# A change to a kernel

A Trainium2 kernel in Tile for eight cores. Each change is traced through the code before it is run; then its result is given, and at the end why.

## The inputs

From the reference program:

~~~python
kernel_name = 'mk_seq_postln_d1_jaxref_r8_093476'
_drawn_inputs = setup_float32
def setup_float32(seed: int=0):
    np.random.seed(seed)
    _w = jnp.asarray
    def _L0_attn_setup():
        import jax, jax.numpy as jnp
        import numpy as np
        HIDDEN = 256
        HEADS = 16
        HEAD_DIM = HIDDEN // HEADS
        NEG = -10000000000.0
        key = jax.random.key(0)
        k1, k2, k3 = jax.random.split(key, 3)
        x = jax.random.normal(k1, (2, 256, HIDDEN), dtype=jnp.float32)
        w_qkv = jax.random.normal(k2, (HIDDEN, 3 * HIDDEN), dtype=jnp.float32) / np.sqrt(HIDDEN)
        w_out = jax.random.normal(k3, (HIDDEN, HIDDEN), dtype=jnp.float32) / np.sqrt(HIDDEN)
        return {'x': x, 'w_qkv': w_qkv, 'w_out': w_out}
    _L0_attn_in = _L0_attn_setup()
    def _L0_ffn_setup():
        import jax, jax.numpy as jnp
        import numpy as np
        NUM_EXPERTS = 32
        TOP_K = 4
        HIDDEN = 256
        INTER = 96
        key = jax.random.key(0)
        k1, k2, k3, k4 = jax.random.split(key, 4)
        hidden_states = jax.random.normal(k1, (4, 64, HIDDEN), dtype=jnp.float32)
        gate = jax.random.normal(k2, (HIDDEN, NUM_EXPERTS), dtype=jnp.float32) * 0.02
        gate_up_proj = jax.random.normal(k3, (NUM_EXPERTS, HIDDEN, 2 * INTER), dtype=jnp.float32) * 0.02
        down_proj = jax.random.normal(k4, (NUM_EXPERTS, INTER, HIDDEN), dtype=jnp.float32) * 0.02
        return {'hidden_states': hidden_states, 'gate': gate, 'gate_up_proj': gate_up_proj, 'down_proj': down_proj}
    _L0_ffn_in = _L0_ffn_setup()
    _d = {'L0_attn_x': _L0_attn_in['x'], 'L0_attn_w_qkv': _L0_attn_in['w_qkv'], 'L0_attn_w_out': _L0_attn_in['w_out'], 'L0_ffn_gate': _L0_ffn_in['gate'], 'L0_ffn_gate_up_proj': _L0_ffn_in['gate_up_proj'], 'L0_ffn_down_proj': _L0_ffn_in['down_proj']}
    _x0 = _d['L0_attn_x']
    _d['L0_attn_x'] = jax.random.normal(jax.random.fold_in(jax.random.key(0), 1), (4, 512, 256), dtype=_x0.dtype)
    del _x0
    return _d
def setup_float32(seed=0):
    import zlib
    import numpy as np
    out = dict(_drawn_inputs(seed))
    spreads = {}
    factors = {'L0_ffn_gate': 8.0, 'L0_ffn_gate_up_proj': 8.0, 'L0_ffn_down_proj': 8.0}
    for name, (base, spread) in spreads.items():
        noise = np.random.default_rng([zlib.crc32(name.encode()), seed]).standard_normal(out[name].shape)
        drawn = base * np.exp(spread * noise) if base else spread * noise
        out[name] = jnp.asarray(drawn.astype(out[name].dtype))
    for name, factor in factors.items():
        out[name] = (out[name] * factor).astype(out[name].dtype)
    return out
def setup_inputs():
    return {k: jnp.asarray(v).astype(jnp.bfloat16) for k, v in setup_float32(0).items()}
~~~

## The kernel

This version passes the check below. Lines that stand in the diff are not repeated here, as marked.

~~~python
import contextlib
import ml_dtypes
import numpy as np
from concourse import bass, mybir
from concourse.masks import make_identity
from concourse.libnrt import (
    PhysicalAddress,
    get_dma_mask_from_physical,
    logical_to_physical_core_id,
)
FP32 = mybir.dt.float32
BF16 = mybir.dt.bfloat16
I32 = mybir.dt.int32
AF = mybir.ActivationFunctionType
ALU = mybir.AluOpType
AX = mybir.AxisListType
NORM_LIMIT = 39000.0
def input_shard_spec():
    return {"L0_attn_x": (("core_a", "core_b"), None, None)}
NEG = -1e30
def mask_table():
    t = np.zeros((2, 128, 384), np.float32)
    k = np.arange(128)
    r = np.arange(64)
    for p in range(2):
        m = np.where(k[:, None] <= 2 * r[None, :] + p, 0.0, NEG)
        t[p, :, 0:64] = m
        t[p, :, 64:128] = m
        for b2 in range(2):
            for kk in range(2):
                if kk < b2:
                    ok = np.ones((64, 128), bool)
                elif kk == b2:
                    ok = k[None, :] <= 2 * r[:, None] + p
                else:
                    ok = np.zeros((64, 128), bool)
                t[p, 64 * b2:64 * b2 + 64, 128 + 128 * kk:256 + 128 * kk] = np.where(ok, 0.0, NEG)
    return t.astype(ml_dtypes.bfloat16)
def gather_route(arm):
    rank = arm.logical % 8
    base = arm.logical - rank
    def phys(r):
        return logical_to_physical_core_id(base + r, arm.node_id_4, trn_type="TRN2")
    lead = phys(0)
    masks = [get_dma_mask_from_physical(phys(r), lead) for r in range(8)]
    return rank, PhysicalAddress.from_phys(lead, node_id=arm.node_id_4), masks
def kernel(tc, ins, outs):
    nc = tc.nc
    x_d = ins["L0_attn_x"]
    wqkv_d = ins["L0_attn_w_qkv"]
    wout_d = ins["L0_attn_w_out"]
    gate_d = ins["L0_ffn_gate"]
    gup_d = ins["L0_ffn_gate_up_proj"]
    dwn_d = ins["L0_ffn_down_proj"]
    out = outs[0]
    mask_d = nc.inline_tensor(mask_table())
    with contextlib.ExitStack() as st:
        cp = st.enter_context(tc.sbuf_pool(name="const", bufs=1))
        wk = st.enter_context(tc.sbuf_pool(name="work", bufs=2))
        hp = st.enter_context(tc.sbuf_pool(name="hwork", bufs=8))
        big = st.enter_context(tc.psum_pool(name="big", bufs=3))
        accp = st.enter_context(tc.psum_pool(name="accp", bufs=1))
        miscp = st.enter_context(tc.psum_pool(name="miscp", bufs=1))
        wqkvr = wqkv_d.rearrange("(p c) n -> p c n", c=2)
        xr = x_d[0].rearrange("(t p) h -> p t h", p=128)
# ... lines 66 to 79 stand in the diff
        x_loc = cp.tile([128, 2, 256], BF16, name="x_loc")
        xq = x_d[0].rearrange("(t i q) h -> q i t h", q=2, i=128)
        wgu = []
        dwn = cp.tile([128, 8, 3, 256], BF16, name="dwn")
        def load_experts(q):
            w = cp.tile([128, 2, 2, 8, 96], BF16, name=f"wgu{q}")
            for c in range(2):
                for gu in range(2):
                    nc.sync.dma_start(out=w[:, c, gu],
                                      in_=gup_d[8 * q:8 * q + 8, c::2, 96 * gu:96 * gu + 96].rearrange("e p f -> p e f"))
            wgu.append(w)
            nc.sync.dma_start(
                out=dwn[:, 2 * q:2 * q + 2],
                in_=dwn_d[8 * q:8 * q + 8].rearrange("(g a) (b j) d -> (a b) g j d", a=4, j=3),
            )
        nc.sync.dma_start(out=wout[:], in_=wout_d.rearrange("(p c) n -> p c n", c=2))
        nc.sync.dma_start(out=x_loc[:], in_=xq[bass.ds(par, 1)])
        nc.sync.dma_start(out=gate[:], in_=gate_d.rearrange("(p c) n -> p c n", c=2))
        for q in range(4):
            load_experts(q)
        warm = cp.tile([128, 512], BF16, name="warm")
        nc.vector.memset(warm[:], 0.0)
        ident = cp.tile([128, 128], BF16, name="ident")
        make_identity(nc, ident[:])
        wqk = cp.tile([128, 2, 2, 16, 32], BF16, name="wqk")
        nc.gpsimd.memset(wqk[:, :, 1, :, 16:32], 0.0)
        nc.vector.memset(wqk[:, :, 0, :, 16:32], 0.0)
        kones = cp.tile([128, 1], FP32, name="kones")
        nc.vector.reduce_sum(out=kones[:], in_=ident[:].rearrange("p (j d) -> p j d", d=32)[:, :, 16:17], axis=AX.XY)
        kfix = cp.tile([128, 1], FP32, name="kfix")
        nc.vector.tensor_scalar(out=kfix[:], in0=kones[:], scalar1=1e38, scalar2=-1e38, op0=ALU.mult, op1=ALU.add)
        nc.vector.tensor_tensor(out=kfix[:], in0=kfix[:], in1=kones[:], op=ALU.add)
        blk = cp.tile([128, 4], BF16, name="blk")
        with nc.allow_low_precision("sums of one entry"):
            nc.vector.reduce_sum(out=blk[:], in_=ident[:].rearrange("p (j d) -> p j d", d=32), axis=AX.X)
        mhalf = cp.tile([128, 1], FP32, name="mhalf")
        nc.vector.memset(mhalf[:], -0.5)
        P_A = cp.tile([128, 16, 256], BF16, name="P_A")
        P_B = cp.tile([128, 16, 512], BF16, name="P_B")
        V = cp.tile([128, 4, 16, 17], BF16, name="V")
        nc.gpsimd.memset(V[:, :, :, 16:17], 1.0)
        nc.gpsimd.memset(P_A[:, :, 0:64], 0.0)
        nc.gpsimd.memset(P_B[:, :, 0:64], 0.0)
        e4 = cp.tile([128, 32], BF16, name="e4")
        with nc.allow_low_precision("sums of one entry"):
            nc.vector.reduce_sum(out=e4[:], in_=ident[:].rearrange("p (k e) -> p e k", k=4), axis=AX.X)
        E128 = cp.tile([128, 32, 32], BF16, name="E128")
        nc.gpsimd.tensor_copy(out=E128[:], in_=e4[:, :, None].to_broadcast([128, 32, 32]))
        iota = cp.tile([128, 4, 32], mybir.dt.uint32, name="iota")
# ... lines 129 to 249 stand in the diff
                mx = fp.tile([128, 16], FP32, name="mx")
                m2 = fp.tile([128, 2], FP32, name="m2")
                sm = fp.tile([128, 2, 256], FP32, name="sm")
                for g in range(4):
                    for jp in range(2):
                        ps = big.tile([128, 2, 512], FP32, name="big")
                        for jj in range(2):
                            j = 2 * jp + jj
                            rows = slice(32 * j, 32 * j + 32)
                            nc.tensor.matmul(ps[:, jj, 0:128 * nk], lhsT=qT[rows, g, 128 * t:128 * t + 128],
                                             rhs=kT[rows, g, 0:128 * nk], start=True, stop=True, tile_position=(32 * j, 0))
                        h0 = 4 * g + 2 * jp
                        nc.vector.tensor_tensor(out=sm[:], in0=ps[:, :, 128 * nk - 256:128 * nk],
                                                in1=cmask[:, None, :].to_broadcast([128, 2, 256]), op=ALU.add)
                        nc.vector.reduce_max(out=mx[:, h0:h0 + 2], in_=sm[:], axis=AX.X)
                        if t:
                            nc.vector.reduce_max(out=m2[:], in_=ps[:, :, 0:256], axis=AX.X)
                            nc.vector.tensor_tensor(out=mx[:, h0:h0 + 2], in0=mx[:, h0:h0 + 2], in1=m2[:], op=ALU.max)
                nc.vector.tensor_scalar(out=kT[:], in0=kT[:], scalar1=kfix[:], scalar2=None, op0=ALU.max)
                nm = fp.tile([128, 16, 32], BF16, name="nm")
                nc.vector.memset(nm[:], 0.0)
                nc.vector.tensor_scalar(out=nm[:, :, 16:17], in0=mx[:, :, None], scalar1=-1.0, scalar2=None, op0=ALU.mult)
                pn = miscp.tile([128, 4, 128], BF16, name="misc")
                for g in range(4):
# ... lines 274 to 306 stand in the diff
            ve = wk.tile([128, 1], FP32, name="ve")
# ... lines 308 to 392 stand in the diff
        def gather(t):
            for arm in tc.SwitchCoreId([mybir.EngineType.Pool, mybir.EngineType.SP], n=256):
                rank, lead, masks = gather_route(arm)
                tcc.remote_dma(every[:, t, rank, :], mine[:, t, :], remote_sem=tcc.sems[t],
                               pid=lead.pnc, routing_id=lead.rid, dma_engine_mask=masks[rank])
                if rank == 0:
# ... lines 399 to 430 stand in the diff
~~~

## The check

Each version is built for the chip and then run in the instruction-level simulator with its race detector on. The run must end, and the outputs must be finite and agree with the reference within bounds. A version can fail by a data race, a semaphore race, a deadlock, NaN or inf, wrong values, a read of memory that it has not written, or a refusal by the build. The simulator fills memory that was never written with NaN and refuses most reads of bytes that still belong to an earlier tile. Tile gives a tile its slot at its first write; tiles of one tag take their slots in the order in which the code first writes them, while other ready work may be reordered; a deadlock over slots is found when the kernel is built.

## Change 1, to the kernel above

~~~diff
--- before.py
+++ after.py
@@ -66,14 +66,14 @@
         wqk_raw = cp.tile([128, 2, 2, 256], BF16, name="wqk_raw")
         x_sb = cp.tile([128, 4, 256], BF16, name="x_sb")
         wv = cp.tile([128, 2, 256], BF16, name="wv")
-        nc.sync.dma_start(out=wqk_raw[:, :, 1], in_=wqkvr[:, :, 256:512])
-        nc.scalar.dma_start(out=x_sb[:, 0:2], in_=xr[:, 0:2])
+        nc.sync.dma_start(out=x_sb[:, 0:2], in_=xr[:, 0:2])
+        nc.scalar.dma_start(out=wqk_raw[:, :, 1], in_=wqkvr[:, :, 256:512])
         nc.sync.dma_start(out=wqk_raw[:, :, 0], in_=wqkvr[:, :, 0:256])
         nc.scalar.dma_start(out=x_sb[:, 2:4], in_=xr[:, 2:4])
+        nc.sync.dma_start(out=wv[:], in_=wqkvr[:, :, 512:768])
         par = nc.sync.partition_id() % 2
         mask_all = cp.tile([128, 384], BF16, name="mask")
         nc.sync.dma_start(out=mask_all[:], in_=mask_d[bass.ds(par, 1), :, :])
-        nc.sync.dma_start(out=wv[:], in_=wqkvr[:, :, 512:768])
         cmask = mask_all[:, 128:384]
         gate = cp.tile([128, 2, 32], BF16, name="gate")
         wout = cp.tile([128, 2, 256], BF16, name="wout")
@@ -129,121 +129,118 @@
         nc.gpsimd.iota(iota[:], pattern=[[0, 4], [1, 32]], base=0, channel_multiplier=0)
         econ = cp.tile([128, 4], FP32, name="econ")
         nc.gpsimd.memset(econ[:], float(np.e))
-        pw = miscp.tile([128, 512], FP32, name="misc")
-        for i in range(6):
-            nc.tensor.matmul(pw[:], lhsT=warm[:, 0:128], rhs=warm[:], start=True, stop=True)
-        nc.vector.tensor_copy(out=wqk[:, :, 1, :, 0:16], in_=wqk_raw[:, :, 1].rearrange("p c (h d) -> p c h d", d=16))
-        nc.scalar.copy(out=wqk[:, :, 0, :, 0:16], in_=wqk_raw[:, :, 0].rearrange("p c (h d) -> p c h d", d=16))
         ppar = nc.tensor.partition_id() % 2
         xT = cp.tile([128, 2, 512], BF16, name="xT")
         kT = cp.tile([128, 4, 512], BF16, name="kT")
         qT = cp.tile([128, 4, 256], BF16, name="qT")
-        def project(hf):
-            pt = big.tile([128, 2, 1024], BF16, name="big")
+        mine = cp.tile([128, 2, 256], BF16, name="mine")
+        def keep_warm(ap, n=1):
+            for _ in range(n):
+                nc.tensor.matmul(ap, lhsT=warm[:, 0:128], rhs=warm[:, 0:ap.free_size()], start=True, stop=True)
+        def xh(hf):
+            return xT[:, :, 256 * hf:256 * hf + 256]
+        def transpose_x(hf, n):
+            pt = miscp.tile([128, 1024], BF16, name="misc")
+            if n:
+                keep_warm(pt[:].bitcast(FP32), n)
             for c in range(2):
                 for t in range(2):
-                    nc.tensor.transpose(pt[:, 0, 256 * c + 128 * t:256 * c + 128 * t + 128], x_sb[:, 2 * hf + t, c::2], ident[:])
-            xh = xT[:, :, 256 * hf:256 * hf + 256]
-            nc.vector.tensor_copy(out=xh, in_=pt[:, 0, 0:512].rearrange("p (c n) -> p c n", c=2))
+                    nc.tensor.transpose(pt[:, 256 * c + 128 * t:256 * c + 128 * t + 128], x_sb[:, 2 * hf + t, c::2], ident[:])
+            nc.vector.tensor_copy(out=xh(hf), in_=pt[:, 0:512].rearrange("p (c n) -> p c n", c=2))
+        def project(hf, gp, n, q_eng):
             pk = big.tile([128, 2, 512], FP32, name="big")
-            pk4 = pk[:].rearrange("p b (g n) -> p (b g) n", g=2)
-            for g in range(4):
+            if n:
+                keep_warm(pk[:, 0, :], n)
+            g0 = 2 * gp
+            for s in range(2):
                 for c in range(2):
-                    nc.tensor.matmul(pk4[:, g, :], lhsT=wqk[:, c, 1, 4 * g:4 * g + 4, :], rhs=xh[:, c, :],
-                                     start=(c == 0), stop=(c == 1))
-            kh = kT[:, :, 256 * hf:256 * hf + 256]
-            if hf == 0:
-                nc.vector.tensor_copy(out=kh[:, 0:2], in_=pk4[:, 0:2])
-                nc.scalar.copy(out=kh[:, 2:4], in_=pk4[:, 2:4])
+                    nc.tensor.matmul(pk[:, 0, 256 * s:256 * s + 256], lhsT=wqk[:, c, 1, 4 * (g0 + s):4 * (g0 + s) + 4, :],
+                                     rhs=xh(hf)[:, c, :], start=(c == 0), stop=(c == 1))
+            nc.vector.tensor_copy(out=kT[:, g0:g0 + 2, 256 * hf:256 * hf + 256],
+                                  in_=pk[:, 0, :].rearrange("p (g n) -> p g n", g=2))
+            for s in range(2):
+                for c in range(2):
+                    rhs = xh(hf)[:, c, :].rearrange("p (i q) -> p q i", q=2)[:, bass.ds(ppar, 1), :]
+                    nc.tensor.matmul(pk[:, 1, 128 * s:128 * s + 128], lhsT=wqk[:, c, 0, 4 * (g0 + s):4 * (g0 + s) + 4, :],
+                                     rhs=rhs, start=(c == 0), stop=(c == 1))
+            q_out = qT[:, g0:g0 + 2, 128 * hf:128 * hf + 128]
+            q_in = pk[:, 1, 0:256].rearrange("p (g n) -> p g n", g=2)
+            if q_eng == "act":
+                nc.scalar.copy(out=q_out, in_=q_in)
             else:
-                nc.vector.tensor_copy(out=kh, in_=pk4)
-            pq = big.tile([128, 2, 512], FP32, name="big")
-            pq4 = pq[:, 0, :].rearrange("p (g n) -> p g n", g=4)
-            for g in range(4):
-                for c in range(2):
-                    rhs = xh[:, c, :].rearrange("p (i q) -> p q i", q=2)[:, bass.ds(ppar, 1), :]
-                    nc.tensor.matmul(pq4[:, g, :], lhsT=wqk[:, c, 0, 4 * g:4 * g + 4, :], rhs=rhs,
-                                     start=(c == 0), stop=(c == 1))
-            qh = qT[:, :, 128 * hf:128 * hf + 128]
-            if hf == 0:
-                nc.scalar.copy(out=qh, in_=pq4)
-            else:
-                nc.vector.tensor_copy(out=qh, in_=pq4)
+                nc.vector.tensor_copy(out=q_out, in_=q_in)
+        def project_v(hf):
+            pvt = accp.tile([128, 512], FP32, name="acc")
             for t in range(2):
                 for c in range(2):
-                    nc.tensor.matmul(pq[:, 1, 256 * t:256 * t + 256], lhsT=xh[:, c, 128 * t:128 * t + 128], rhs=wv[:, c, :],
+                    nc.tensor.matmul(pvt[:, 256 * t:256 * t + 256], lhsT=xh(hf)[:, c, 128 * t:128 * t + 128], rhs=wv[:, c, :],
                                      start=(c == 0), stop=(c == 1))
-            nc.vector.tensor_copy(out=V[:, 2 * hf:2 * hf + 2, :, 0:16],
-                                  in_=pq[:, 1, :].rearrange("p (t h d) -> p t h d", t=2, d=16))
-        flags = cp.tile([1, 2], I32, name="flags")
-        mnorm = cp.tile([128, 2, 2], BF16, name="mnorm")
-        pm_sb = cp.tile([1, 2, 2], FP32, name="pm_sb")
-        def norms(hf):
-            ks = wk.tile([128, 4, 256], BF16, name="ks")
-            qs = wk.tile([128, 4, 128], BF16, name="qs")
+            nc.vector.tensor_copy(out=V[:, 2 * hf:2 * hf + 2, :, 0:16], in_=pvt[:].rearrange("p (t h d) -> p t h d", t=2, d=16))
+        flags = cp.tile([1, 1], I32, name="flags")
+        ks = cp.tile([128, 2, 4, 256], BF16, name="ks")
+        qs = cp.tile([128, 2, 4, 128], BF16, name="qs")
+        def squares(hf):
             kh = kT[:, :, 256 * hf:256 * hf + 256]
             qh = qT[:, :, 128 * hf:128 * hf + 128]
-            nc.gpsimd.tensor_tensor(out=ks[:], in0=kh, in1=kh, op=ALU.mult)
-            nc.gpsimd.tensor_tensor(out=qs[:], in0=qh, in1=qh, op=ALU.mult)
-            pn = miscp.tile([128, 12, 4], FP32, name="misc")
-            for g in range(4):
-                for t in range(2):
-                    nc.tensor.matmul(pn[:, 2 * g + t, :], lhsT=ks[:, g, 128 * t:128 * t + 128], rhs=blk[:], start=True, stop=True)
-                nc.tensor.matmul(pn[:, 8 + g, :], lhsT=qs[:, g, :], rhs=blk[:], start=True, stop=True)
+            nc.gpsimd.tensor_tensor(out=ks[:, hf], in0=kh, in1=kh, op=ALU.mult)
+            nc.gpsimd.tensor_tensor(out=qs[:, hf], in0=qh, in1=qh, op=ALU.mult)
+        def norms_1():
+            pn = miscp.tile([128, 24, 4], FP32, name="misc")
+            for hf in range(2):
+                for g in range(4):
+                    for t in range(2):
+                        nc.tensor.matmul(pn[:, 8 * hf + 2 * g + t, :], lhsT=ks[:, hf, g, 128 * t:128 * t + 128], rhs=blk[:], start=True, stop=True)
+                    nc.tensor.matmul(pn[:, 16 + 4 * hf + g, :], lhsT=qs[:, hf, g, :], rhs=blk[:], start=True, stop=True)
+            mnorm = wk.tile([128, 2], BF16, name="mnorm")
             with nc.allow_low_precision("a bound with a margin"):
-                nc.vector.reduce_max(out=mnorm[:, hf, 0:1], in_=pn[:, 0:8, :], axis=AX.XY)
-                nc.vector.reduce_max(out=mnorm[:, hf, 1:2], in_=pn[:, 8:12, :], axis=AX.XY)
-            if hf:
-                nc.vector.tensor_tensor(out=mnorm[:, 1, 0:1], in0=mnorm[:, 1, 0:1], in1=mnorm[:, 0, 0:1], op=ALU.max)
+                nc.vector.reduce_max(out=mnorm[:, 0:1], in_=pn[:, 0:16, :], axis=AX.XY)
+                nc.vector.reduce_max(out=mnorm[:, 1:2], in_=pn[:, 16:24, :], axis=AX.XY)
+            return mnorm
+        def norms_2(mnorm):
             pt = miscp.tile([1, 2, 128], FP32, name="misc")
             for i in range(2):
-                nc.tensor.matmul(pt[0:1, i, :], lhsT=mnorm[:, hf, i:i + 1], rhs=ident[:], start=True, stop=True)
-            nc.vector.reduce_max(out=pm_sb[:, hf, :], in_=pt[:], axis=AX.X)
-            nc.vector.tensor_scalar(out=flags[:, hf:hf + 1], in0=pm_sb[:, hf, 0:1], scalar1=pm_sb[:, hf, 1:2],
+                nc.tensor.matmul(pt[0:1, i, :], lhsT=mnorm[:, i:i + 1], rhs=ident[:], start=True, stop=True)
+            pm = wk.tile([1, 2], FP32, name="pm")
+            nc.vector.reduce_max(out=pm[:], in_=pt[:], axis=AX.X)
+            nc.vector.tensor_scalar(out=flags[:], in0=pm[:, 0:1], scalar1=pm[:, 1:2],
                                     scalar2=NORM_LIMIT, op0=ALU.mult, op1=ALU.is_gt)
-        mine = cp.tile([128, 2, 256], BF16, name="mine")
-        def scores_A():
-            for gp in range(2):
-                for jp in range(2):
-                    ps = big.tile([128, 2, 512], FP32, name="big")
+        def scores_A(gp, jp):
+            ps = big.tile([128, 2, 512], FP32, name="big")
+            for jj in range(2):
+                nc.tensor.matmul(ps[:, jj, 0:384].rearrange("p (s k) -> p s k", s=2)[:, :, 0:128], lhsT=ident[:],
+                                 rhs=mask_all[:, None, 0:128].to_broadcast([128, 2, 128]),
+                                 start=True, stop=False, skip_group_check=True)
+            for s in range(2):
+                g = 2 * gp + s
+                lo = 192 * s
+                for w0, k0, q0, n in ((64, 0, 0, 128), (0, 128, 64, 64)):
                     for jj in range(2):
-                        nc.tensor.matmul(ps[:, jj, 0:384].rearrange("p (s k) -> p s k", s=2)[:, :, 0:128], lhsT=ident[:],
-                                         rhs=mask_all[:, None, 0:128].to_broadcast([128, 2, 128]),
-                                         start=True, stop=False, skip_group_check=True)
-                    for s in range(2):
-                        g = 2 * gp + s
-                        for jj in range(2):
-                            j = 2 * jp + jj
-                            lo = 192 * s
-                            rows = slice(32 * j, 32 * j + 32)
-                            nc.tensor.matmul(ps[:, jj, lo + 64:lo + 192], lhsT=kT[rows, g, 0:128], rhs=qT[rows, g, 0:128],
-                                             start=False, stop=True, tile_position=(32 * j, 0),
-                                             skip_group_check=True)
-                            nc.tensor.matmul(ps[:, jj, lo:lo + 64], lhsT=kT[rows, g, 128:256], rhs=qT[rows, g, 64:128],
-                                             start=False, stop=True, tile_position=(32 * j, 0),
-                                             skip_group_check=True)
-                    dst = P_A[:].rearrange("p (gp s jp jj) k -> p gp jp jj s k", gp=2, s=2, jp=2)[:, gp, jp, :, :, 64:256]
-                    nc.scalar.activation(out=dst, in_=ps[:, :, 0:384].rearrange("p b (s k) -> p b s k", s=2),
-                                         func=AF.Exp, scale=0.25)
-        def scores_B():
-            for g in range(4):
-                for jp in range(2):
-                    ps = big.tile([128, 2, 512], FP32, name="big")
-                    for jj in range(2):
-                        nc.tensor.matmul(ps[:, jj, :].rearrange("p (n k) -> p n k", k=64)[:, 0:6:5, :], lhsT=ident[:],
-                                         rhs=mask_all[:, 0:128].rearrange("p (n k) -> p n k", k=64),
-                                         start=True, stop=False, skip_group_check=True)
-                    for kt in range(4):
-                        for jj in range(2):
-                            j = 2 * jp + jj
-                            rows = slice(32 * j, 32 * j + 32)
-                            n = 64 if kt == 3 else 128
-                            o0 = 0 if kt == 3 else 64 + 128 * kt
-                            nc.tensor.matmul(ps[:, jj, o0:o0 + n], lhsT=kT[rows, g, 128 * kt:128 * kt + 128],
-                                             rhs=qT[rows, g, 256 - n:256], start=False, stop=True,
-                                             tile_position=(32 * j, 0), skip_group_check=True)
-                    h0 = 4 * g + 2 * jp
-                    nc.scalar.activation(out=P_B[:, h0:h0 + 2, 64:512], in_=ps[:, :, 0:448], func=AF.Exp, scale=0.25)
+                        j = 2 * jp + jj
+                        rows = slice(32 * j, 32 * j + 32)
+                        nc.tensor.matmul(ps[:, jj, lo + w0:lo + w0 + n], lhsT=kT[rows, g, k0:k0 + 128], rhs=qT[rows, g, q0:q0 + n],
+                                         start=False, stop=True, tile_position=(32 * j, 0), skip_group_check=True)
+            dst = P_A[:].rearrange("p (gp s jp jj) k -> p gp jp jj s k", gp=2, s=2, jp=2)[:, gp, jp, :, :, 64:256]
+            nc.scalar.activation(out=dst, in_=ps[:, :, 0:384].rearrange("p b (s k) -> p b s k", s=2),
+                                 func=AF.Exp, scale=0.25)
+        def scores_B(g, jp, n):
+            ps = big.tile([128, 2, 512], FP32, name="big")
+            if n:
+                keep_warm(ps[:, 0, :], n)
+            for jj in range(2):
+                nc.tensor.matmul(ps[:, jj, :].rearrange("p (n k) -> p n k", k=64)[:, 0:6:5, :], lhsT=ident[:],
+                                 rhs=mask_all[:, 0:128].rearrange("p (n k) -> p n k", k=64),
+                                 start=True, stop=False, skip_group_check=True)
+            for kt in range(4):
+                for jj in range(2):
+                    j = 2 * jp + jj
+                    rows = slice(32 * j, 32 * j + 32)
+                    nq = 64 if kt == 3 else 128
+                    o0 = 0 if kt == 3 else 64 + 128 * kt
+                    nc.tensor.matmul(ps[:, jj, o0:o0 + nq], lhsT=kT[rows, g, 128 * kt:128 * kt + 128],
+                                     rhs=qT[rows, g, 256 - nq:256], start=False, stop=True,
+                                     tile_position=(32 * j, 0), skip_group_check=True)
+            h0 = 4 * g + 2 * jp
+            nc.scalar.activation(out=P_B[:, h0:h0 + 2, 64:512], in_=ps[:, :, 0:448], func=AF.Exp, scale=0.25)
         def subtract_max(t):
             nk = 4 if t else 2
             with tc.sbuf_pool(name=f"fb{t}", bufs=1) as fp:
@@ -274,33 +271,35 @@
                     nc.tensor.transpose(pn[:, g, :], nm[:, 4 * g:4 * g + 4, :].rearrange("p h d -> p (h d)"), ident[:])
                 qh = qT[:, :, 128 * t:128 * t + 128]
                 nc.vector.tensor_tensor(out=qh, in0=qh, in1=pn[:], op=ALU.add)
-        def pv(t, po):
+        def pv(t, po, heads):
             P = P_B if t else P_A
             nk = 4 if t else 2
-            for h in range(16):
+            for h in heads:
                 for kt in range(nk):
                     z = 0 if kt == nk - 1 else 128 + 128 * kt
                     nc.tensor.matmul(po[:, h, :], lhsT=P[:, h, z:z + 128], rhs=V[:, kt, h, :],
                                      start=(kt == 0), stop=(kt == nk - 1))
-        def attend(t, po):
+        def normalise(t, po):
             rc = wk.tile([128, 16, 1], FP32, name="rc")
             nc.vector.reciprocal(out=rc[:], in_=po[:, :, 16:17])
             at = wk.tile([128, 16, 16], BF16, name="at")
             nc.vector.tensor_tensor(out=at[:], in0=po[:, :, 0:16], in1=rc[:].to_broadcast([128, 16, 16]), op=ALU.mult)
+            return at
+        def transpose_attn(at):
             ptr = miscp.tile([128, 2, 128], BF16, name="misc")
             atf = at[:].rearrange("p h d -> p (h d)")
             for c in range(2):
                 nc.tensor.transpose(ptr[:, c, :], atf[:, c::2], ident[:])
             aT = wk.tile([128, 2, 128], BF16, name="aT")
             nc.vector.tensor_copy(out=aT[:], in_=ptr[:])
-            py = accp.tile([128, 256], FP32, name="acc")
-            nc.tensor.matmul(py[:], lhsT=ident[:], rhs=x_loc[:, t, :], start=True, stop=False)
+            return aT
+        def out_project(t, aT, py):
+            nc.tensor.matmul(py, lhsT=ident[:], rhs=x_loc[:, t, :], start=True, stop=False)
             for c in range(2):
-                nc.tensor.matmul(py[:], lhsT=aT[:, c, :], rhs=wout[:, c, :], start=False, stop=(c == 1))
-            return py
+                nc.tensor.matmul(py, lhsT=aT[:, c, :], rhs=wout[:, c, :], start=False, stop=(c == 1))
         def ln(py):
             stt = wk.tile([128, 6], FP32, name="stt")
-            nc.vector.bn_stats(out=stt[:], in_=py[:])
+            nc.vector.bn_stats(out=stt[:], in_=py)
             mv = wk.tile([128, 2], FP32, name="mv")
             nc.vector.bn_aggr(out=mv[:], in_=stt[:])
             rs = wk.tile([128, 1], FP32, name="rs")
@@ -308,85 +307,89 @@
             nc.vector.tensor_scalar(out=ve[:], in0=mv[:, 1:2], scalar1=1e-5, scalar2=None, op0=ALU.add)
             nc.gpsimd.tensor_tensor(out=rs[:], in0=ve[:], in1=mhalf[:], op=ALU.pow)
             return mv, rs
-        def mid(t, py):
+        def norm1(t, py):
             mv, rs = ln(py)
             hl = wk.tile([128, 2, 256], BF16, name="hl")
-            nc.vector.tensor_scalar(out=hl[:, 0, :], in0=py[:], scalar1=mv[:, 0:1], scalar2=rs[:], op0=ALU.subtract, op1=ALU.mult)
+            nc.vector.tensor_scalar(out=hl[:, 0, :], in0=py, scalar1=mv[:, 0:1], scalar2=rs[:], op0=ALU.subtract, op1=ALU.mult)
             x1 = wk.tile([128, 256], FP32, name="x1")
-            if t:
-                nmr = wk.tile([128, 1], FP32, name="nmr")
-                nc.vector.tensor_scalar(out=nmr[:], in0=mv[:, 0:1], scalar1=rs[:], scalar2=-1.0, op0=ALU.mult, op1=ALU.mult)
-                nc.scalar.activation(out=x1[:], in_=py[:], func=AF.Identity, bias=nmr[:], scale=rs[:])
-            else:
-                nc.vector.tensor_scalar(out=x1[:], in0=py[:], scalar1=mv[:, 0:1], scalar2=rs[:], op0=ALU.subtract, op1=ALU.mult)
+            nc.vector.tensor_scalar(out=x1[:], in0=py, scalar1=mv[:, 0:1], scalar2=rs[:], op0=ALU.subtract, op1=ALU.mult)
             nc.vector.tensor_tensor(out=hl[:, 1, :], in0=x1[:], in1=hl[:, 0, :], op=ALU.subtract)
-            hT = wk.tile([128, 2, 2, 128], BF16, name="hT")
-            for s in range(2):
-                ptr = miscp.tile([128, 2, 128], BF16, name="misc")
-                for c in range(2):
-                    nc.tensor.transpose(ptr[:, c, :], hl[:, s, c::2], ident[:])
-                nc.vector.tensor_copy(out=hT[:, s], in_=ptr[:])
+            return hl
+        def transpose_h(hl, hT, s):
+            ptr = miscp.tile([128, 2, 128], BF16, name="misc")
+            for c in range(2):
+                nc.tensor.transpose(ptr[:, c, :], hl[:, s, c::2], ident[:])
+            nc.vector.tensor_copy(out=hT[:, s], in_=ptr[:])
+        def logits(hT):
             pl = miscp.tile([128, 32], FP32, name="misc")
             for s in range(2):
                 for c in range(2):
                     nc.tensor.matmul(pl[:], lhsT=hT[:, s, c, :], rhs=gate[:, c, :], start=(s + c == 0), stop=(s + c == 2))
-            return hl, hT, pl
-        def route(t, pl):
+            return pl
+        def route_1a(pl):
             mx = wk.tile([128, 8], FP32, name="mx")
             nc.vector.max(out=mx[:], in_=pl[:])
             ix = wk.tile([128, 8], mybir.dt.uint32, name="ix")
             nc.vector.max_index(out=ix[:], in_max=mx[:], in_values=pl[:])
+            dm = wk.tile([128, 4], FP32, name="dm")
+            nc.vector.tensor_scalar(out=dm[:], in0=mx[:, 0:4], scalar1=mx[:, 0:1], scalar2=None, op0=ALU.subtract)
+            oh = wk.tile([128, 4, 32], BF16, name="oh")
+            nc.vector.tensor_tensor(out=oh[:], in0=iota[:], in1=ix[:, 0:4, None].to_broadcast([128, 4, 32]), op=ALU.is_equal)
+            return dm, oh
+        def route_1b(t, dm, oh):
             ex = wk.tile([128, 4], FP32, name="ex")
             sm = wk.tile([128, 1], FP32, name="sm")
             if t:
-                dm = wk.tile([128, 4], FP32, name="dm")
-                nc.vector.tensor_scalar(out=dm[:], in0=mx[:, 0:4], scalar1=mx[:, 0:1], scalar2=None, op0=ALU.subtract)
                 nc.gpsimd.tensor_tensor(out=ex[:], in0=econ[:], in1=dm[:], op=ALU.pow)
                 nc.vector.reduce_sum(out=sm[:], in_=ex[:], axis=AX.X)
             else:
-                nm = wk.tile([128, 1], FP32, name="nm1")
-                nc.vector.tensor_scalar(out=nm[:], in0=mx[:, 0:1], scalar1=-1.0, scalar2=None, op0=ALU.mult)
-                nc.scalar.activation(out=ex[:], in_=mx[:, 0:4], func=AF.Exp, bias=nm[:], accum_out=sm[:])
-            oh = wk.tile([128, 4, 32], BF16, name="oh")
-            nc.vector.tensor_tensor(out=oh[:], in0=iota[:], in1=ix[:, 0:4, None].to_broadcast([128, 4, 32]), op=ALU.is_equal)
+                nc.scalar.activation(out=ex[:], in_=dm[:], func=AF.Exp, accum_out=sm[:])
             rsm = wk.tile([128, 1], FP32, name="rsm")
             nc.vector.reciprocal(out=rsm[:], in_=sm[:])
             ow = wk.tile([128, 4, 32], BF16, name="ow")
             nc.vector.scalar_tensor_tensor(out=ow[:], in0=oh[:], scalar=rsm[:], in1=ex[:, :, None].to_broadcast([128, 4, 32]),
                                            op0=ALU.mult, op1=ALU.mult)
+            return ow
+        def route_2(ow):
             ptt = miscp.tile([128, 128], BF16, name="misc")
             nc.tensor.transpose(ptt[:], ow[:].rearrange("p k e -> p (k e)"), ident[:])
             rT = wk.tile([128, 128], BF16, name="rT")
             nc.vector.tensor_copy(out=rT[:], in_=ptt[:])
-            R = wk.tile([128, 8, 128], BF16, name="R")
-            for hf in range(2):
-                pr = miscp.tile([128, 4, 128], FP32, name="misc")
-                for eg in range(4):
-                    nc.tensor.matmul(pr[:, eg, :], lhsT=E128[:, 16 * hf + 4 * eg:16 * hf + 4 * eg + 4, :], rhs=rT[:], start=True, stop=True)
-                nc.vector.tensor_copy(out=R[:, 4 * hf:4 * hf + 4, :], in_=pr[:])
-            return R
-        def moe(t, hl, hT, R):
-            po = accp.tile([128, 256], FP32, name="acc")
+            return rT
+        def route_3(rT, R, hf):
+            pr = miscp.tile([128, 4, 128], FP32, name="misc")
+            for eg in range(4):
+                nc.tensor.matmul(pr[:, eg, :], lhsT=E128[:, 16 * hf + 4 * eg:16 * hf + 4 * eg + 4, :], rhs=rT[:], start=True, stop=True)
+            nc.vector.tensor_copy(out=R[:, 4 * hf:4 * hf + 4, :], in_=pr[:])
+        def residual(po, hl):
             for s in range(2):
                 nc.tensor.matmul(po[:], lhsT=ident[:], rhs=hl[:, s, :], start=(s == 0), stop=False)
-            for eg in range(8):
-                pg = big.tile([128, 2, 512], FP32, name="big")
-                for gu in range(2):
-                    for j in range(3):
-                        for c in range(2):
-                            w = wgu[eg // 2][:, c, gu, 4 * (eg % 2):4 * (eg % 2) + 4, :].rearrange("p a f -> p (a f)")[:, j::3]
-                            nc.tensor.matmul(pg[:, gu, 128 * j:128 * j + 128], lhsT=w, rhs=hT[:, 0, c, :],
-                                             start=(c == 0), stop=(c == 1))
-                s = hp.tile([128, 384], BF16, name="s")
-                nc.scalar.activation(out=s[:], in_=pg[:, 0, 0:384], func=AF.Silu)
-                h1 = hp.tile([128, 384], BF16, name="h1")
-                nc.vector.tensor_tensor(out=h1[:], in0=s[:], in1=pg[:, 1, 0:384], op=ALU.mult)
-                h2 = hp.tile([128, 3, 128], BF16, name="h2")
-                nc.vector.tensor_tensor(out=h2[:], in0=h1[:].rearrange("p (j n) -> p j n", j=3),
-                                        in1=R[:, eg:eg + 1, :].to_broadcast([128, 3, 128]), op=ALU.mult)
+        def gate_up(hT, eg):
+            pg = big.tile([128, 2, 512], FP32, name="big")
+            for gu in range(2):
                 for j in range(3):
-                    nc.tensor.matmul(po[:], lhsT=h2[:, j, :], rhs=dwn[:, eg, j, :], start=False, stop=(eg == 7 and j == 2))
-            mv, rs = ln(po)
+                    for c in range(2):
+                        w = wgu[eg // 2][:, c, gu, 4 * (eg % 2):4 * (eg % 2) + 4, :].rearrange("p a f -> p (a f)")[:, j::3]
+                        nc.tensor.matmul(pg[:, gu, 128 * j:128 * j + 128], lhsT=w, rhs=hT[:, 0, c, :],
+                                         start=(c == 0), stop=(c == 1))
+            return pg
+        def act_1(pg):
+            s = hp.tile([128, 384], BF16, name="s")
+            nc.scalar.activation(out=s[:], in_=pg[:, 0, 0:384], func=AF.Silu)
+            h1 = hp.tile([128, 384], BF16, name="h1")
+            nc.vector.tensor_tensor(out=h1[:], in0=s[:], in1=pg[:, 1, 0:384], op=ALU.mult)
+            return h1
+        def act_2(h1, R, eg):
+            h2 = hp.tile([128, 3, 128], BF16, name="h2")
+            eng = nc.gpsimd if eg % 2 else nc.vector
+            eng.tensor_tensor(out=h2[:], in0=h1[:].rearrange("p (j n) -> p j n", j=3),
+                              in1=R[:, eg:eg + 1, :].to_broadcast([128, 3, 128]), op=ALU.mult)
+            return h2
+        def down(po, h2, eg):
+            for j in range(3):
+                nc.tensor.matmul(po[:], lhsT=h2[:, j, :], rhs=dwn[:, eg, j, :], start=False, stop=(eg == 7 and j == 2))
+        def norm2(t, po):
+            mv, rs = ln(po[:])
             nc.vector.tensor_scalar(out=mine[:, t, :], in0=po[:], scalar1=mv[:, 0:1], scalar2=rs[:], op0=ALU.subtract, op1=ALU.mult)
         every = cp.tile([128, 2, 8, 256], BF16, name="every")
         tcc = st.enter_context(tc.collective(replica_groups=[list(range(8))], shared_outs=[every[:]], sems=2))
@@ -399,32 +402,141 @@
                     tcc.wait_inc(tcc.sems[t], sum(m.bit_count() for m in masks), acquire=[every[:, t]])
                     o = out[:, 256 * t:256 * t + 256, :].rearrange("n (i p) h -> i n (p h)", p=2)
                     nc.sync.dma_start(out=o, in_=every[:, t, :, :].rearrange("i (n p) h -> i n (p h)", p=2))
-        project(0)
-        norms(0)
-        scores_A()
-        po_a = accp.tile([128, 16, 17], FP32, name="acc")
-        pv(0, po_a)
-        project(1)
-        fa = nc.values_load(flags[0:1, 0:1], min_val=0, max_val=1)
-        with tc.If(fa > 0):
-            subtract_max(0)
-            scores_A()
-            pv(0, po_a)
-        ya = attend(0, po_a)
-        hl_a, hT_a, pl_a = mid(0, ya)
-        scores_B()
-        R_a = route(0, pl_a)
-        norms(1)
-        fb = nc.values_load(flags[0:1, 1:2], min_val=0, max_val=1)
-        with tc.If(fb > 0):
-            subtract_max(1)
-            scores_B()
-        po_b = accp.tile([128, 16, 17], FP32, name="acc")
-        pv(1, po_b)
-        yb = attend(1, po_b)
-        hl_b, hT_b, pl_b = mid(1, yb)
-        R_b = route(1, pl_b)
-        moe(0, hl_a, hT_a, R_a)
-        gather(0)
-        moe(1, hl_b, hT_b, R_b)
-        gather(1)
+        def emit():
+            transpose_x(0, 6)
+            nc.vector.tensor_copy(out=wqk[:, :, 1, :, 0:16], in_=wqk_raw[:, :, 1].rearrange("p c (h d) -> p c h d", d=16))
+            nc.scalar.copy(out=wqk[:, :, 0, :, 0:16], in_=wqk_raw[:, :, 0].rearrange("p c (h d) -> p c h d", d=16))
+            project(0, 0, 2, "act")
+            project(0, 1, 0, "act")
+            transpose_x(1, 0)
+            scores_A(0, 0)
+            scores_A(0, 1)
+            squares(0)
+            project(1, 0, 0, "dve")
+            project_v(0)
+            scores_A(1, 0)
+            scores_A(1, 1)
+            project(1, 1, 0, "dve")
+            project_v(1)
+            squares(1)
+            po_a = accp.tile([128, 16, 17], FP32, name="acc")
+            pv(0, po_a, range(8))
+            scores_B(0, 0, 0)
+            pv(0, po_a, range(8, 16))
+            at = normalise(0, po_a)
+            scores_B(0, 1, 0)
+            aT = transpose_attn(at)
+            scores_B(1, 0, 1)
+            py_a = accp.tile([128, 256], FP32, name="acc")
+            out_project(0, aT, py_a[:])
+            hl_a = norm1(0, py_a[:])
+            scores_B(1, 1, 1)
+            scores_B(2, 0, 1)
+            hT_a = wk.tile([128, 2, 2, 128], BF16, name="hT")
+            transpose_h(hl_a, hT_a, 0)
+            transpose_h(hl_a, hT_a, 1)
+            r_a = route_1a(logits(hT_a))
+            scores_B(2, 1, 1)
+            mnorm = norms_1()
+            ow_a = route_1b(0, *r_a)
+            norms_2(mnorm)
+            flag = nc.values_load(flags[0:1, 0:1], min_val=0, max_val=1)
+            with tc.If(flag > 0):
+                subtract_max(0)
+                for gp in range(2):
+                    for jp in range(2):
+                        scores_A(gp, jp)
+                po_f = accp.tile([128, 16, 17], FP32, name="acc")
+                pv(0, po_f, range(16))
+                aT_f = transpose_attn(normalise(0, po_f))
+                py_f = accp.tile([128, 256], FP32, name="acc")
+                out_project(0, aT_f, py_f[:])
+                hl_f = norm1(0, py_f[:])
+                nc.vector.tensor_copy(out=hl_a[:], in_=hl_f[:])
+                transpose_h(hl_a, hT_a, 0)
+                transpose_h(hl_a, hT_a, 1)
+                ow_f = route_1b(0, *route_1a(logits(hT_a)))
+                nc.vector.tensor_copy(out=ow_a[:], in_=ow_f[:])
+            scores_B(3, 0, 1)
+            rT_a = route_2(ow_a)
+            scores_B(3, 1, 1)
+            R_a = wk.tile([128, 8, 128], BF16, name="R")
+            route_3(rT_a, R_a, 0)
+            route_3(rT_a, R_a, 1)
+            with tc.If(flag > 0):
+                subtract_max(1)
+                for g in range(4):
+                    for jp in range(2):
+                        scores_B(g, jp, 0)
+            po_m = accp.tile([128, 256], FP32, name="acc")
+            residual(po_m, hl_a)
+            h1 = {}
+            h2 = {}
+            def G(t, eg):
+                h1[t, eg] = act_1(gate_up(hT[t], eg))
+            def S(t, eg):
+                h2[t, eg] = act_2(h1[t, eg], R[t], eg)
+            hT = {0: hT_a}
+            R = {0: R_a}
+            G(0, 0)
+            G(0, 1)
+            po_b = big.tile([128, 2, 512], FP32, name="big")
+            pob = po_b[:, 0, 0:272].rearrange("p (h d) -> p h d", d=17)
+            pv(1, pob, range(16))
+            at = normalise(1, pob)
+            S(0, 0)
+            G(0, 2)
+            aT = transpose_attn(at)
+            down(po_m, h2[0, 0], 0)
+            S(0, 1)
+            out_project(1, aT, po_b[:, 1, 0:256])
+            G(0, 3)
+            hl_b = norm1(1, po_b[:, 1, 0:256])
+            down(po_m, h2[0, 1], 1)
+            S(0, 2)
+            G(0, 4)
+            down(po_m, h2[0, 2], 2)
+            hT_b = wk.tile([128, 2, 2, 128], BF16, name="hT")
+            transpose_h(hl_b, hT_b, 0)
+            transpose_h(hl_b, hT_b, 1)
+            hT[1] = hT_b
+            S(0, 3)
+            G(0, 5)
+            down(po_m, h2[0, 3], 3)
+            ow_b = route_1b(1, *route_1a(logits(hT_b)))
+            S(0, 4)
+            G(0, 6)
+            down(po_m, h2[0, 4], 4)
+            S(0, 5)
+            G(0, 7)
+            down(po_m, h2[0, 5], 5)
+            rT_b = route_2(ow_b)
+            S(0, 6)
+            G(1, 0)
+            R_b = wk.tile([128, 8, 128], BF16, name="R")
+            R[1] = R_b
+            route_3(rT_b, R_b, 0)
+            down(po_m, h2[0, 6], 6)
+            S(0, 7)
+            G(1, 1)
+            route_3(rT_b, R_b, 1)
+            down(po_m, h2[0, 7], 7)
+            S(1, 0)
+            G(1, 2)
+            norm2(0, po_m)
+            gather(0)
+            po_n = miscp.tile([128, 256], FP32, name="misc")
+            residual(po_n, hl_b)
+            down(po_n, h2[1, 0], 0)
+            S(1, 1)
+            for eg in range(3, 8):
+                G(1, eg)
+                down(po_n, h2[1, eg - 2], eg - 2)
+                S(1, eg - 1)
+            down(po_n, h2[1, 6], 6)
+            S(1, 7)
+            down(po_n, h2[1, 7], 7)
+            norm2(1, po_n)
+            gather(1)
+        with tc.manual_schedule():
+            emit()
~~~

### Trace

1. The diff, in order.
   - Load hunk: `x_sb[:, 0:2]` moves to the sync queue, `wqk_raw[:, :, 1]` to the scalar queue, and the `wv` load moves ahead of the mask load.
   - Projection hunk: `project` is split by head-group pair; `transpose_x` goes to tag `misc`, V to tag `acc`; `keep_warm` is new; norms are merged into one flag; `scores_A`/`scores_B` become one call per PSUM tile.
   - Attention hunk: `pv` takes heads; `attend`/`mid`/`route`/`moe` are cut into pieces; odd `h2` products go to gpsimd.
   - Last hunk: `emit()` under `tc.manual_schedule()` interleaves everything; `po_b` is in `big`, `po_n` in `misc`; two If blocks share one flag.

2. Loads. Every destination is the same slice as before: `wqk_raw[:, :, 1]` from columns 256:512, `x_sb[:, 0:2]` from `xr[:, 0:2]`, `wv` from 512:768. `wv` is declared above its new load, and that load needs no `par`. Only the issuing queue or the place in it changes, and each reader still depends on its tile. Closed.

3. PSUM space. `big` is [128, 2, 512] fp32, two banks, times 3 gives 6; `acc` is at most 512 fp32, one bank; `misc` at most 2048 bytes, one bank. Total 8 of 8 banks. It fits.

4. `transpose_x(0, 6)`. `pt[:].bitcast(FP32)` turns 1024 bf16 into 512 fp32, so `warm[:, 0:ap.free_size()]` is 512 wide. `warm` is memset earlier. Four transposes then write columns 0:512 in runs of 128, even and word aligned, and the copy reads only 0:512. Are the warm-up values able to leak? A 2-byte transpose overwrites and never accumulates, by the Trainium skill's PSUM page, so they cannot.

5. `project`. For gp=0: g0=0, s=0,1 fill `pk[:, 0, 0:256]` and 256:512. The second group's start clears the bank's bits, not data, and the first group is already finished. q goes to `pk[:, 1, 0:128]` and 128:256; the copy reads 0:256. For gp=1, g0=2 and the slices are `kT[:, 2:4]`. `wqk` columns 0:16 are copied in `emit` before `project(0, 0, 2, "act")`, and 16:32 are memset earlier. DVE reads bank 0 while PE writes bank 1: separate banks. No unwritten column is read.

6. `project_v(hf)` fills all 512 columns of `pvt` in two sequential groups and writes `V[:, 0:2]`, then `V[:, 2:4]`. `pv(0, ...)` reads kt 0,1 and `pv(1, ...)` kt 0..3, both after their writers.

7. `scores_A(0, 0)`. The mask matmul with start covers columns 0:128 and 192:320 of bank jj. For s=0, window (64, 128) accumulates on 64:128 and overwrites 128:192, whose bits are clear; window (0, 64) accumulates on 0:64. For s=1, lo=192 gives the same pattern. Could row tiles share a bank? j=2jp+jj writes only bank jj, so rows 32j of one bank are one row tile per PSUM tile, and the mask matmul uses every row group ahead of it. All of 0:384 is written before the Exp.

8. `scores_B(g, jp, n)`. The parameter `n` now counts warm-ups; the width became `nq`, used in `o0:o0 + nq` and `256 - nq:256`. kt=0 gives 64:192, kt=1 192:320, kt=2 320:448, kt=3 0:64 with the masks at blocks 0 and 5. The warm-up into bank 0 sets all bits, but the mask matmul's start clears them. Correct.
   Halves: the first call comes after `project(1, 1, ...)`, so `kT` and `qT` are complete.

9. Norms. `pn` indices: k reaches 8+6+1=15, q reaches 16+4+3=23; the reductions read 0:16 and 16:24. `flags` is [1, 1] and is written from `pm` before `values_load`. With q and k entries of unit scale, the squared norms are about 16 per head, so the product stays far below 39000 and neither If body is taken. The merged bound is only more cautious.

10. Does the `acc` tag, one slot, lock? Order: pvt, pvt, `po_a`, `py_a`, (`po_f`, `py_f`), `po_m`. `po_a` is last read by `normalise(0, po_a)` before `py_a` is written; `py_a` by `norm1` before the If; `po_m` is written after both Ifs and read by `norm2(0, po_m)`, and nothing later uses `acc`. No cycle.

11. The `misc` tag: each of pt, ptr, pl, pn, norms pt, ptt, pr is evacuated within its function or by the next call (`route_1a(logits(...))`). `po_n` is held longest; its first write is `residual(po_n, hl_b)`, after `route_3(rT_b, R_b, 1)`, and no `misc` tile follows. Closed.

12. The `big` tag, three slots: `po_b` is first written by `pv(1, pob, ...)` after G(0,0), G(0,1), and is held through `norm1(1, po_b[:, 1, 0:256])`. In that span G(0,2) and G(0,3) use the other two, and each `gate_up` is consumed at once by `act_1`. Inside `po_b`, PV fills bank 0 (272 columns), and `out_project` bank 1 with its own start, so DVE on bank 0 and PE on bank 1 stay apart.

13. `wk` with two slots. `hl`: hl_a, hl_f, hl_b; hl_a is last read by `residual(po_m, hl_a)`, before hl_b's write. `ow`: ow_a with ow_f, then ow_b after `route_2(ow_a)`. `hT` and `R` have two tiles each. `hp` has 8 slots and only a few h1 or h2 live at once. None waits on a later reader.

14. MoE order. S(0,0) follows both `route_3(rT_a, ...)`; S(1,0) follows both `route_3(rT_b, ...)`. down on `po_m` runs 0..7. For `po_n`: 0, then eg=3 gives down 1 and S(1,2), eg=5 gives down 3 and S(1,4), eg=7 gives down 5 and S(1,6), then 6, S(1,7), 7. Every h2 exists first, and each expert group is added once. The open accumulation stays in its own bank, so starts elsewhere cannot clear it.

15. Engine legality: the gpsimd product reads `h1` and `R`, both SBUF, and writes SBUF `h2`; `squares` likewise. Each is elementwise, so no Q7 core needs another's partitions. `route_1b(0, ...)` takes Exp of `dm`, already max-subtracted, with the sum in `sm`; it equals the old bias form.

16. Gather: `mine[:, t]` is written by `norm2(t, ...)` just before `gather(t)`; `every`, the sems and the waits are unchanged. Rank 0's SP wait holds up no load that later work needs, because all loads are issued earlier.

17. Weighing: no fault found. The riskiest new access is `po_b` sharing a `big` slot for PV and projection, closed by `out_project(1, aT, po_b[:, 1, 0:256])` using the other bank and by two slots staying free. What remains uncertain is how the builder treats Ifs and the core switch under `manual_schedule`. The forecast is that the version passes.

Verdict before the run: it passes the check (chance of passing: 79 in 100).

### Result

The version passed the check.

## Why change 1 passed

A near version deadlocked:

~~~text
concourse.bass_interp.DeadlockException: Deadlock detected!
Tile misc_483 (needed by I-484, InstMatmult from kernel.py::192) is waiting for a slot of tag 'misc' (without tag= or offset=, a tile's tag is its name) of pool 'miscp' (bufs=1); all of that tag's slots are held by misc_465.
If the tiles on a line above must be live at the same time, raise bufs= for their tag or give some of them another tag.
Core 0, ins I-485, InstMatmult from kernel.py::192 deadlocked waiting for instruction I-484, InstMatmult from kernel.py::192 to start in instruction I-485
[cut]
~~~

From that version to this one (the hunks that bear on the fault; 2 others are left out):

~~~diff
--- before.py
+++ after.py
@@ -327,22 +327,22 @@
                     nc.tensor.matmul(pl[:], lhsT=hT[:, s, c, :], rhs=gate[:, c, :], start=(s + c == 0), stop=(s + c == 2))
             return pl
-        def route_1(t, pl):
+        def route_1a(pl):
             mx = wk.tile([128, 8], FP32, name="mx")
             nc.vector.max(out=mx[:], in_=pl[:])
             ix = wk.tile([128, 8], mybir.dt.uint32, name="ix")
             nc.vector.max_index(out=ix[:], in_max=mx[:], in_values=pl[:])
+            dm = wk.tile([128, 4], FP32, name="dm")
+            nc.vector.tensor_scalar(out=dm[:], in0=mx[:, 0:4], scalar1=mx[:, 0:1], scalar2=None, op0=ALU.subtract)
+            oh = wk.tile([128, 4, 32], BF16, name="oh")
+            nc.vector.tensor_tensor(out=oh[:], in0=iota[:], in1=ix[:, 0:4, None].to_broadcast([128, 4, 32]), op=ALU.is_equal)
+            return dm, oh
+        def route_1b(t, dm, oh):
             ex = wk.tile([128, 4], FP32, name="ex")
             sm = wk.tile([128, 1], FP32, name="sm")
             if t:
-                dm = wk.tile([128, 4], FP32, name="dm")
-                nc.vector.tensor_scalar(out=dm[:], in0=mx[:, 0:4], scalar1=mx[:, 0:1], scalar2=None, op0=ALU.subtract)
                 nc.gpsimd.tensor_tensor(out=ex[:], in0=econ[:], in1=dm[:], op=ALU.pow)
                 nc.vector.reduce_sum(out=sm[:], in_=ex[:], axis=AX.X)
             else:
-                nm = wk.tile([128, 1], FP32, name="nm1")
-                nc.vector.tensor_scalar(out=nm[:], in0=mx[:, 0:1], scalar1=-1.0, scalar2=None, op0=ALU.mult)
-                nc.scalar.activation(out=ex[:], in_=mx[:, 0:4], func=AF.Exp, bias=nm[:], accum_out=sm[:])
-            oh = wk.tile([128, 4, 32], BF16, name="oh")
-            nc.vector.tensor_tensor(out=oh[:], in0=iota[:], in1=ix[:, 0:4, None].to_broadcast([128, 4, 32]), op=ALU.is_equal)
+                nc.scalar.activation(out=ex[:], in_=dm[:], func=AF.Exp, accum_out=sm[:])
             rsm = wk.tile([128, 1], FP32, name="rsm")
             nc.vector.reciprocal(out=rsm[:], in_=sm[:])
@@ -436,9 +436,9 @@
             transpose_h(hl_a, hT_a, 0)
             transpose_h(hl_a, hT_a, 1)
-            pl_a = logits(hT_a)
+            r_a = route_1a(logits(hT_a))
             scores_B(2, 1, 1)
             mnorm = norms_1()
+            ow_a = route_1b(0, *r_a)
             norms_2(mnorm)
-            ow_a = route_1(0, pl_a)
             flag = nc.values_load(flags[0:1, 0:1], min_val=0, max_val=1)
             with tc.If(flag > 0):
~~~

The easiest place to break was the single slot of tag `misc` (`miscp`, `bufs=1`). `logits(hT_a)` writes `pl` there, and `norms_1()` then writes its `pn` to the same slot, so both reads of `pl`, `max` and `max_index`, must be issued first. The line `r_a = route_1a(logits(hT_a))` does this: `route_1a` performs both reads and passes on only the SBUF tiles `dm` and `oh`. `route_1b` can then follow `norms_1()` without holding PSUM.

In the near version `pl_a = logits(hT_a)` left `pl` unread until `ow_a = route_1(0, pl_a)`, after both `norms_1()` and `norms_2(mnorm)`. The message has misc_483, needed by matmul I-484, waiting while misc_465 holds the only slot; counted from the hunk headers, its `kernel.py::192` is the `pn` matmul on `ks` in `norms_1`, and `pl_a` is the `misc` tile written just before `pn`. The cycle: `pn`'s matmuls wait for the release of `pl_a`; that needs `nc.vector.max`, which the code places on the vector queue behind the `reduce_max` of `pn`, and that waits for the matmuls. `emit()` runs under `tc.manual_schedule()`, and the deadlock shows that this order was kept, since `max` had its input and could otherwise have run first. The one-slot rule comes from the message and `bufs=1`; the order comes from the code. Tile found the cycle while building, so no program reached a chip.

The trace in hindsight. The forecast was right. Step 11 decided it: it requires each `misc` tile to be evacuated "within its function or by the next call (`route_1a(logits(...))`)", which is exactly what the near version lacked. It did not work through `norms_1()` following `logits(hT_a)`, and step 17 ranked `po_b` as the riskiest place instead. Recounted: 6+1+1 = 8 banks; `pn` indices reach 15 and 23; `scores_B` windows 64:192, 192:320, 320:448 and 0:64. Step 9's "about 16 per head" is an estimate. The pass settles, for the simulator, step 17's doubt about the Ifs and core switch under `manual_schedule`. The branches behind `flag` are, by that estimate, likely not exercised.

To carry over. When a function is split and its calls are interleaved by hand around a one-slot PSUM tag, check that every read of the tile in the slot is issued before the next first write of that tag, following each engine's queue order.
